# A change to a kernel

A Trainium2 kernel in raw Bass. Each change is traced through the code before it is run; then its result is given, and at the end why.

## The inputs

From the reference program:

~~~python
kernel_name = 'mk_decoder_postln_d1_seqx_r2_31b922'
~~~

The reference program's inputs, by name, type and shape:

~~~text
x: float32 [16, 224, 512]
ctx_2048: float32 [16, 750, 1024]
mask_BxS2_if0: int32 [16, 750]
L0_attn_norm_w: float32 [512]
L0_attn_in_proj_w: float32 [2048, 512]
L0_attn_conv_w: float32 [1024, 4]
L0_attn_conv_b: float32 [1024]
L0_attn_x_proj_w: float32 [64, 1024]
L0_attn_dt_proj_w: float32 [1024, 32]
L0_attn_dt_proj_b: float32 [1024]
L0_attn_A_log: float32 [1024, 16]
L0_attn_Dp: float32 [1024]
L0_attn_out_proj_w: float32 [512, 1024]
L0_xattn_W_in: float32 [512, 512]
L0_xattn_b_in: float32 [512]
L0_xattn_g_res: float32 [512]
L0_xattn_g_init: float32 [1024]
L0_ffn_Wr: float32 [512, 8]
L0_ffn_W1: float32 [8, 512, 2048]
L0_ffn_W2: float32 [8, 2048, 512]
~~~

## The kernel

This version passes the check below. Parts that the changes do not touch are left out, as marked.

~~~python
def build_decoder(nc, t):
    from contextlib import ExitStack
    import concourse.bass as bass
    from concourse import mybir
    fp32, fp32r, i32 = mybir.dt.float32, mybir.dt.float32r, mybir.dt.int32
    ALU, ACT, AX = mybir.AluOpType, mybir.ActivationFunctionType, mybir.AxisListType.X
    NB, L, D = t["x"].shape
    P = 128
    H = L // 2
    DC = D // P
    DI = t["w_out"].shape[0]
    KB = DI // P
    PAIRS = KB // 2
    NS = t["a_log"].shape[1] // KB
    R = t["w_dt"].shape[0] - 1
    DCTX = t["ctx"].shape[2]
    PL = t["patch_lens"].shape[1]
    E, _, F = t["w1"].shape
# ... lines 19 to 24 left out
    QN = 4
    Q = NS // QN
    SLOTS = KB * Q
    SUB = QN * L
# ... lines 29 to 36 left out
    with ctx:
        def sb(name, shape, dt=fp32):
            return ctx.enter_context(nc.sbuf_tensor(name, shape, dt))
        def sem(name):
            return ctx.enter_context(nc.semaphore(name))
        def dram(name, shape, dt=fp32):
            return nc.dram_tensor(name, shape, dt, kind="Internal").ap()
        plan, size = {}, [0]
# ... lines 45 to 60 left out
        ident, ones = const(P), const(P)
        before = const(H)
# ... lines 63 to 65 left out
        token0, s_iota = const(2 * NB).rearrange("p (b h) -> p b h", b=NB), const(2)
        s_back, s_from = const(2), const(2)
        eps, neg_depool, eps_sq, one_row = const(1), const(1), const(1), const(1)
        w_dt = sb("w_dt_sb", [R + 1, DI])
# ... lines 70 to 77 left out
        norm_w, g_res = part(DC), part(DC)
# ... lines 79 to 84 left out
        mask = sb("mask", [H, 2, NB])
# ... lines 86 to 92 left out
        slot_i = sb("slot_i", [H, 2], i32)
        before_n = sb("before_n", [H, E])
        mst = sb("mst", [H, 6])
# ... lines 96 to 101 stand in the diff
        bc = flat("bc").rearrange("p (w n l) -> p w n l", w=2, n=NS)
        u = flat("u").rearrange("p (k n l) -> p k n l", k=4, n=QN)
        u_flat = flat("u").rearrange("p (k m) -> p k m", k=4)
        delta = flat("delta").rearrange("p (k l) -> p k l", k=KB)
        dx = flat("dx").rearrange("p (k l) -> p k l", k=KB)
# ... lines 107 to 111 left out
        sp3 = flat("sp3").rearrange("p (i k l) -> p i k l", i=2, k=2)
        w_in = flat("w_in").rearrange("p (c e) -> p c e", c=DC)
# ... lines 114 to 116 left out
        diag = flat("diag").rearrange("p (k m) -> p k m", k=KB)
        x_res = flat("x_res").rearrange("p (h d) -> p h d", h=2)
        r = flat("r").rearrange("p (h d) -> p h d", h=2)
# ... lines 120 to 129 stand in the diff
        moe_at = [0]
        def moe(name, n):
            moe_at[0] += n
# ... lines 133 to 135 left out
        NW = DC * GF * P
        for g in range(NG):
            with nc.sbuf_tensor(f"weights{g}", [P, 2 * NW], fp32) as as_loaded:
                pass
# ... lines 140 to 143 left out
            EARLY += moe_at[0] <= plan["gate"][0]
        xe_hi, xe_lo = [moe(f"xe_{part}", DC * CAP).rearrange("p (c n) -> p c n", c=DC) for part in ("hi", "lo")]
        HR = 4
        h_hi, h_lo = [moe(f"hidden_{part}", HR * CAP).rearrange("p (f n) -> p f n", f=HR) for part in ("hi", "lo")]
        xrow = [moe(f"xrow{k}", CM * ROW).rearrange("p (m d) -> p m d", m=CM) for k in range(2)]
        res = [moe(f"res{m}", D)[0:H] for m in range(CM)]
        oT = moe("results_T", DC * CAP).rearrange("p (c n) -> p c n", c=DC)
# ... lines 151 to 158 stand in the diff
        wb = [ctx.enter_context(nc.psum_tensor(f"work{i}", [P, 512], fp32)) for i in range(2)]
# ... lines 160 to 171 stand in the diff
            "xT_loaded", "sq_ready", "lnv_ready", "rinv_ready", "xn_ready"))
        w_full = [sem(f"work_full{k}") for k in range(4)]
        w_free = [sem(f"work_free{k}") for k in range(4)]
        tap_ready, cv_step, conv_done, xc_ready, gate_ready = map(sem, ("tap_ready", "conv_step", "conv_done", "xc_ready", "gate_ready"))
        bc_stored = sem("bc_stored")
        bc_loaded = [sem(f"bc_loaded{q}") for q in range(Q)]
        sp_step, sp_ready, dl_step, delta_done = map(sem, (
            "softplus_step", "softplus_ready", "delta_step", "delta_done"))
        decay_ready, u_ready, scan_done, p_ready, pooled_ready, sum_done, y_done = map(sem, (
            "decay_ready", "u_ready", "scan_done", "p_ready", "pooled_ready", "sum_done", "y_done"))
        x_res_loaded, ctx_loaded, ctx_step, ctx_ready = map(sem, ("x_res_loaded", "ctx_loaded", "ctx_step", "ctx_ready"))
        mask_taken, g_exp = map(sem, ("mask_taken", "depool_exp"))
        mv_step, n1_step, n2_step, normed, token_set, hx_ready, out0_ready, out0_stored = map(sem, (
            "moments_step", "norm1_step", "norm2_step", "rows_normalised", "token_set", "hx_ready", "out0_ready", "out0_stored"))
        rt_step, ex_ready, scattered = map(sem, ("router_step", "router_exp_ready", "rows_scattered"))
        row_loaded = [sem("row_loaded0"), sem("row_loaded1")]
        w_loaded = [sem(f"weights_loaded{g}") for g in range(NG)]
        w_hi, w1_split, w2_split = map(sem, ("weights_hi", "w1_split", "w2_split"))
        t_full, t_hi, t_split, h_full, hid_hi, hid_split, h_used, o_full, o_copied, b_full, o_free = map(sem, (
            "xeT_full", "xeT_hi", "xeT_split", "hidden_full", "hidden_hi", "hidden_split", "hidden_used", "o_full", "o_copied", "rows_back", "o_free"))
        mm_step, me_step, ids_ready = map(sem, ("moe_moments_step", "moe_rstd_step", "ids_ready"))
        out_scattered = [sem("out_scattered0"), sem("out_scattered1")]
        wait_kept = sem("wait_kept")
        def need(eng, s, value):
            if not isinstance(value, int) or value > 0:
                eng.wait_ge(s, value)
        def apart(eng):
            eng.sem_inc(wait_kept, 1)
        JOB_BANK = {"xi0": 0, "xi1": 1, "xi2": 0, "xi3": 1, "tx0": 1, "tx1": 1, "rt": 0, "rank": 1, "xp": 0, "out0": 0,
                    "out1": 1, "dt0": 0, "dt1": 0, "dt2": 1, "dt3": 1, "z0": 1, "z1": 0, "z2": 1, "z3": 0, "t0": 1, "t1": 0,
                    "plug": 1, "ssq": 0, "xatt0": 1, "xatt1": 1}
        PE_AT = {"xi0.0": 0, "xi0.1": 0.01, "xi1.0": 0.02, "xi1.1": 0.03, "xi2.0": 2, "xi2.1": 2.01, "tx0": 3, "tx1": 3.01,
                 "rt": 3.02, "xi3.0": 3.03, "xi3.1": 3.04, "out0.0": 4, "out0.1": 7, "out0.2": 7.01, "out0.3": 7.02,
                 "out1.0": 8, "out1.1": 10, "out1.2": 10.01, "out1.3": 10.02, "xp": 11, "dt0": 11.01, "t0": 12, "rank": 14,
                 "dt1": 15, "z0.0": 16, "z0.1": 16.01, "z1.0": 16.02, "z1.1": 16.03, "plug": 16.04, "z2.0": 20,
                 "z2.1": 20.01, "z3.0": 20.02, "z3.1": 20.03, "dt2": 21, "t1": 23, "dt3": 24, "ssq": 24.01, "xatt0.0": 27,
                 "xatt0.1": 27.01, "xatt0.2": 28, "xatt1.0": 29, "xatt1.1": 29.01, "xatt1.2": 29.02}
        ACT_AT = {"norm2.0": 0, "tap0": 3, "tap1": 3.01, "norm2.1": 4, "tap2": 4.01, "tx0": 5, "tx1": 5.01, "tap3": 8,
                  "drop0": 10, "drop1": 10.01, "silu": 11, "hx0": 13, "xp": 15, "sq0": 15.01, "exp": 16, "t0": 16.01,
                  "sp0": 16.02, "sp1": 18, "z0": 19, "sq1": 19.01, "depool": 20, "z1": 21, "hx1": 23, "z2": 24, "z3": 24.01,
                  "sp2": 25, "square": 26, "t1": 26.01, "sp3": 27, "logs": 30}
        DVE_AT = {"norm21.0": 1, "norm21.1": 2, "norm21.2": 3, "conv0.1": 3.01, "conv0.2": 3.02, "conv0.3": 3.03,
                  "conv1.1": 3.04, "conv1.2": 3.05, "conv1.3": 3.06, "conv2.1": 4, "conv2.2": 4.01, "conv2.3": 4.02,
                  "best.0": 6, "best.1": 6.01, "best.2": 6.02, "best.3": 6.03, "best.4": 6.04, "gate3": 8, "conv3.1": 10,
                  "conv3.2": 10.01, "conv3.3": 10.02, "res0.0": 10.03, "res0.1": 10.04, "res0.2": 12, "gate0": 13,
                  "w_xa": 14, "res1.0": 14.01, "res1.1": 14.02, "mask": 15, "corr0": 16, "chance.0": 17, "chance.1": 17.01,
                  "slots.0": 17.02, "slots.1": 17.03, "slots.2": 17.04, "slots.3": 17.05, "res1.2": 18, "corr1": 18.01,
                  "patches": 20, "gate1": 23, "corr2": 25, "corr3": 27, "gate2": 29, "norm20.0": 30, "norm20.1": 30.01,
# ... lines 220 to 230 stand in the diff
        DVE_DRAIN = in_order("""norm21.0 mask gate3 norm21.1 norm21.2 res0.0 patches res0.1 res0.2 res1.0 res1.1 res1.2 best.0
                                best.1 best.2 best.3 best.4 chance.0 chance.1 slots.0 slots.1 slots.2 slots.3 norm20.0 norm20.1
                                norm20.2""")
        POOL_DRAIN = in_order("""ctx scatter""")
        FIRST_PART = lambda at, job: at[job if job in at else job + ".0"]
        BANKS = tuple(tuple(sorted((j for j in JOB_BANK if JOB_BANK[j] == k), key=lambda j: FIRST_PART(PE_AT, j))) for k in range(4))
        AHEAD = {"ssq": 2, "xi0": 1, "xi1": 1, "xi2": 1, "xi3": 1, "xp": 1, "dt0": 1, "dt1": 1, "dt2": 1, "dt3": 1,
                 "z0": 1, "z1": 1, "z2": 1, "z3": 1,
# ... lines 239 to 242 left out
        jobs_of = {s: [[n for n in names if 0 <= s + AHEAD[n] < NB] for names in BANKS] for s in range(FIRST, NB + 2)}
        first_jobs = sorted(sum(jobs_of[-1], []), key=lambda j: FIRST_PART(PE_FIRST, j))
        jobs_of[-1] = [first_jobs[k::4] for k in range(4)]
        for s in (NB, NB + 1):
# ... lines 247 to 249 left out
        for s in range(FIRST, NB + 2):
            base_of[s + 1] = [n + len(names) for n, names in zip(base_of[s], jobs_of[s])]
        def job(step, name):
            k = bank_of[name]
            if isinstance(step, int):
# ... lines 255 to 285 left out
        def run_steps(eng, body):
# ... lines 287 to 291 left out
            for s in range(LAST - 3, NB + 2):
                body(s, s % 2)
        assert (LAST - 3 - FULL0) % 2 == 0
        def woven(side, main, scan, after=None):
            due = next(side, NEVER)
            for s in range(SLOTS):
                if scan:
# ... lines 299 to 301 left out
                if scan and after:
# ... lines 303 to 305 left out
        def together(at, *parts):
            due = [next(part, None) for part in parts]
            while any(due):
                first = min((i for i, name in enumerate(due) if name), key=lambda i: at[due[i]])
                yield at[due[first]]
                due[first] = next(parts[first], None)
        decays = [ring[:, 0, 0:SUB], ring[:, 1, 0:SUB]]
        block = ctx.enter_context(nc.Block())
        @block.sync
        def _(sp):
            sp.dma_start(cst[:], t["cst"]).then_inc(s_cst, 16)
            sp.dma_start(pl_i, t["patch_lens"]).then_inc(s_pl, 16)
            sp.dma_start(xT, t["xT"].rearrange("(c p) n -> p c n", p=P)[:, :, 0:L]).then_inc(xT_loaded, 16)
            sp.dma_start(small[:], t["small"]).then_inc(s_small, 16)
            for half, landed in ((0, s_win), (1, s_winz)):
# ... lines 321 to 332 stand in the diff
            sp.dma_start(decay[H:H + 1, 0, :].rearrange("p (h l) -> p h l", h=2), t["cst"][0:2, P:P + H].unsqueeze(0)
                         ).then_inc(s_wrest, 16)
            sp.dma_start(w_xa, t["w_xa"].rearrange("(c p) d -> p c d", p=P)).then_inc(s_wrest, 16)
            sp.dma_start(w_out, t["w_out"].rearrange("(k p) d -> p k d", p=P)).then_inc(s_wrest, 16)
            sp.dma_start(wr[:], t["wr"].rearrange("(c p) e -> p c e", p=P)).then_inc(s_wrest, 16)
            sp.dma_start(g_bc[:], t["g_init"].partition_broadcast(H)).then_inc(s_wrest, 16)
            def body(b, par):
                pre, pro, scan, epi, tail = stages(b)
                nxt = b + 1
                if pro:
                    job_copied(sp, b, "xp")
                    apart(sp)
                    for q in range(Q):
                        need(sp, bc_loaded[q], b * 32)
                    sp.dma_start(bc_dram[1 - par], dbl[2 * R:3 * R, :]).then_inc(bc_stored, 16)
                if scan:
                    if epi:
                        job_copied(sp, b, "out1")
                        apart(sp)
                    sp.dma_start(x_res[0:H], t["x"].rearrange("b (h p) d -> b p h d", p=H)[b]).then_inc(x_res_loaded, 16)
# ... lines 353 to 360 stand in the diff
                            apart(sp)
                            product_made(sp, b, SLOTS - Q + q)
                        for w in range(2):
                            rows = bc_dram[1 - par, w * NS + q * QN:w * NS + (q + 1) * QN, :]
                            sp.dma_start(bc[:, w, q * QN:(q + 1) * QN, :], rows.partition_broadcast(P)
                                         ).then_inc(bc_loaded[q], 16)
                if scan:
                    if epi:
                        k, n = job(b, "xatt1")
                        sp.wait_ge(w_full[k], n + 1)
                        apart(sp)
                    sp.dma_start(ctxt[0:H], t["ctx"][:, 0:L, :].rearrange("b (c p) d -> b p c d", p=H)[b]).then_inc(ctx_loaded, 16)
                if pre:
                    if not isinstance(b, int) or b + 3 < NB:
                        sp.wait_ge(xn_ready, b + 3)
                        apart(sp)
# ... lines 377 to 379 left out
                if isinstance(b, int) and b == 0:
                    sp.wait_ge(s_pat, 2)
                    sp.dma_start(xe_dram.rearrange("(m q) d -> q m d", q=H),
                                 x2e[:, 0:1, :].to_broadcast([H, E * CM, ROW])).then_inc(s_prefill, 16)
# ... lines 384 to 404 left out
            sp.wait_ge(sum_done, NB * SLOTS)
            sp.wait_ge(out0_stored, NB * 32 - 32)
            for g in range(EARLY):
                load_weights(0, g)
            sp.wait_ge(scattered, NB * 32)
            sp.wait_ge(out0_stored, NB * 32)
# ... lines 411 to 420 left out
            sp.wait_ge(out0_stored, NB * 32)
        @block.scalar
        def _(act):
            nc.scalar.preload_act_table_set(EXP_SET)
            act.wait_ge(s_small, 16)
# ... lines 426 to 429 left out
            act.wait_ge(s_cst, 16)
            def hx_rows(e, h):
# ... lines 432 to 442 left out
                nc.scalar.activation(hx[0:H, h], r[0:H, h], ACT.Identity, scale=v[:, 3:4], bias=v[:, 5:6]).then_inc(hx_ready, 1)
# ... lines 444 to 463 left out
            def dropped_rows(e, h):
                v = ln[:, 2 + h]
                act.wait_ge(n2_step, e * 14 + (7 * h + 7))
                nc.scalar.activation(hx[0:H, h], r[0:H, h], ACT.Identity, scale=v[:, 7:8], bias=v[:, 8:9]).then_inc(out0_ready, 1)
                act.wait_ge(out0_ready, e * 2 + (h + 1))
                act.dma_start(out_rows[bass.ds(e * L + h * H, H), :], hx[0:H, h]).then_inc(out0_stored, 16)
# ... lines 470 to 479 left out
            def logs(b):
                pre, pro = stages(b)[0:2]
# ... lines 482 to 497 left out
            def context_squares(e, j):
                if j == 0:
                    act.wait_ge(ctx_loaded, e * 16 + 16)
                for half in (1, 0):
                    nc.scalar.activation(ctxt[0:H, j, D:2 * D], ctxt[0:H, j, half * D:half * D + D], ACT.Square,
                                         accum_out=cs[:, j, half:half + 1]).then_inc(ctx_step, 1)
                    act.wait_ge(ctx_step, e * 11 + (4 * j + 2 - half))
# ... lines 505 to 526 left out
            def gates(b, par):
                pre, pro, scan = stages(b)[0:3]
# ... lines 529 to 545 left out
            def side(b, par):
                pre, pro, scan, epi, tail = stages(b)
                nxt, e, e2 = b + 1, b - 1, b - 2
                first = isinstance(b, int) and b == -1
                def weights():
                    yield "w_z"
                    act.wait_ge(s_winz, 16 * DC)
                    for c in range(DC):
                        nc.scalar.activation(w_in[:, c, DI:2 * DI], w_in[:, c, DI:2 * DI], ACT.Copy, scale=norm_w[:, c:c + 1]).then_inc(s_wz, 1)
                    yield "skip"
                    for k in range(KB):
                        nc.scalar.activation(diag[:, k, :], ident, ACT.Copy, scale=d_skip[:, k:k + 1]).then_inc(s_diag, 1)
# ... lines 558 to 595 left out
                def residuals():
                    for h in range(2):
                        yield f"hx{h}"
                        hx_rows(e, h)
                def context():
# ... lines 601 to 609 left out
                def next_rows():
                    yield "square"
                    act.wait_ge(xT_loaded, (b + 2) * 16 + 16)
                    if pro:
                        k, n = job(b, "z3")
                        act.wait_ge(w_full[k], n + 1)
                    nc.scalar.activation(xn, xT, ACT.Square).then_inc(sq_ready, 1)
                def logarithms():
                    yield "logs"
                    logs(b)
                return together(ACT_FIRST if first else ACT_DRAIN if not scan and not pre else ACT_AT, *(part() for part, there in (
                    (rows, tail), (routing, tail), (dropped, tail), (taps, pro), (silus, pro or scan), (channels, pro), (steps, pro),
                    (gate_inputs, pro), (residuals, epi), (context, epi), (depool, epi), (next_rows, pre), (logarithms, pre or pro),
                    (weights, first)) if there))
            def body(b, par):
                def main(s):
                    k, q = s // Q, s % Q
                    if s - 2 in POOLED:
                        act.wait_ge(scan_done, b * SLOTS + (s - 1))
                    else:
# ... lines 630 to 635 stand in the diff
                                                    scale=a_neg[:, n:n + 1])
                    last.then_inc(decay_ready, 1)
                woven(side(b, par), main, stages(b)[2])
                if isinstance(b, int) and b == 1:
                    act.wait_ge(s_prefill, 16)
            run_steps(act, body)
            def split_weights(e, g, k):
                if k == 0:
                    act.wait_ge(w_loaded[g], e * 32 + 32)
                nc.scalar.activation(r32((w1_hi, w2_hi)[k][g]), (w1, w2)[k][g], ACT.Copy).then_inc(w_hi, 1)
# ... lines 646 to 650 left out
            def copy_results(e):
                for c in (0, 2):
                    act.wait_ge(o_full, e * DC + (c + 1))
                    if c == 0 and (not isinstance(e, int) or e > 0):
                        act.wait_ge(b_full, e * CM)
                    nc.scalar.activation(oT[:, c, :], o_bank[c][:, 0:CAP], ACT.Copy).then_inc(o_copied, 1)
            def take_rows(e):
                for m in range(CM):
                    act.wait_ge(t_full, e * CM + (m + 1))
                    nc.scalar.activation(r32(xe_hi[:, :, m * H:(m + 1) * H]), t_bank[m % 2][:, 0:DC * H].rearrange("p (c n) -> p c n", c=DC),
                                         ACT.Copy).then_inc(t_hi, 1)
            def expert(e, last=False):
                later = not isinstance(e, int) or e > 0
                if later:
                    copy_results(e - 1)
                for f in range(FK):
# ... lines 667 to 673 left out
                    nc.scalar.activation(r32(h_hi[:, f % HR, :]), h_bank[f % 2][:, 0:CAP], ACT.Relu).then_inc(hid_hi, 1)
# ... lines 675 to 692 left out
                norm3(E - 1, m)
        @block.gpsimd
        def _(pool):
# ... lines 696 to 703 stand in the diff
                nc.gpsimd.tensor_tensor(delta[:, k], relu, w1p[:, k], ALU.add).then_inc(dl_step, 1)
                pool.wait_ge(dl_step, n + 2)
                nc.gpsimd.tensor_tensor(dx[:, k], delta[:, k], xc[:, par, k], ALU.mult).then_inc(dl_step, 1)
                pool.wait_ge(dl_step, n + 3)
                apart(pool)
                nc.gpsimd.memset(delta[:, k, 0:1], BIG_STEP).then_inc(delta_done, 1)
            def side(b, par):
                pre, pro, scan, epi, tail = stages(b)
# ... lines 712 to 719 left out
                def scatter():
# ... lines 721 to 725 left out
                    apart(pool)
# ... lines 727 to 731 left out
                def context():
                    yield "ctx"
                    pool.wait_ge(ctx_step, e * 11 + 8)
                    if isinstance(b, int) and b == 1:
                        pool.wait_ge(s_wrest, 16 * 8)
                    v = ctxt[0:H, :, 0:D]
                    nc.gpsimd.tensor_tensor(v, v, g_bc[:].unsqueeze(1).to_broadcast([H, 2, D]), ALU.mult).then_inc(ctx_ready, 1)
                def next_rows():
                    yield "xn"
                    pool.wait_ge(rinv_ready, b + 3)
                    nc.gpsimd.tensor_tensor(xn, xT, rinv[:, 1:2, :].to_broadcast([P, DC, L]), ALU.mult).then_inc(xn_ready, 1)
                return together(POOL_DRAIN if not scan and not pre else POOL_AT, *(part() for part, there in (
                    (late_steps, scan), (first_steps, pro), (scatter, tail), (context, epi), (next_rows, pre)) if there))
            def body(b, par):
# ... lines 746 to 751 stand in the diff
                        pool.wait_ge(delta_done, b * 4 + (s // (2 * Q) + 1))
                    nc.gpsimd.tensor_tensor(u[:, s % 4], dx[:, k:k + 1, :].to_broadcast([P, QN, L]),
                                            bc[:, 0, q * QN:(q + 1) * QN, :], ALU.mult).then_inc(u_ready, 1)
                    if s - 2 in POOLED:
                        q = (s - 2) % Q
                        pool.wait_ge(scan_done, b * SLOTS + (s - 1))
                        nc.gpsimd.tensor_tensor(u[:, (s - 2) % 4], u[:, (s - 2) % 4], bc[:, 1, q * QN:(q + 1) * QN, :], ALU.mult
# ... lines 759 to 761 left out
            pool.wait_ge(out0_stored, NB * 32)
            def expert(e, par):
                pool.wait_ge(ids_ready, e + 1)
                for m in range(CM):
                    pool.wait_ge(mm_step, e * (3 * CM) + (3 * m + 3))
                    apart(pool)
                    nc.gpsimd.indirect_dma_start(
                        out=out_rows, out_offset=bass.IndirectOffsetOnAxis(ap=ids[:, par, m:m + 1], axis=0),
                        in_=res[m], in_offset=None, bounds_check=NB * L - 1, oob_is_err=False,
# ... lines 771 to 775 left out
        def _(dve):
            step = [0]
            def pl(ins):
                step[0] += 1
                ins.then_inc(s_plstep, 1)
                dve.wait_ge(s_plstep, step[0])
# ... lines 782 to 785 left out
            nc.vector.memset(pl_z, 0.0)
            dve.wait_ge(s_pl, 16)
            pl(nc.vector.tensor_copy(pl_w, pl_i))
# ... lines 789 to 808 stand in the diff
                job_copied(dve, step_of, name)
                nc.vector.bn_stats(st[:], r[0:H, h]).then_inc(mv_step, 1)
                yield f"{piece}.2"
                dve.wait_ge(mv_step, n + 1)
                apart(dve)
                nc.vector.bn_aggr(ln[:, k, 0:2], st[:]).then_inc(mv_step, 1)
            def layer_norm2(step_of, e, h):
# ... lines 816 to 819 left out
                nc.vector.scalar_tensor_tensor(r[0:H, h], r[0:H, h], ln[:, h, 7:8], bank[0:H, 0:D], ALU.mult, ALU.add).then_inc(free, 1)
                yield from moments(e, 2 + h, h, step_of, f"xatt{h}", f"norm2{h}")
            def gated(b, par, j):
# ... lines 823 to 826 left out
                nc.vector.tensor_tensor(v, v, yb[j % 2][:, 0:2 * L].rearrange("p (k l) -> p k l", k=2), ALU.mult).then_inc(y_done, 1)
            def conv(b, par, j):
                nxt = b + 1
                n = nxt * 16 + 4 * j
                for tap in range(1, 4):
# ... lines 832 to 835 left out
                    for i in range(2):
# ... lines 837 to 840 left out
                        ins = nc.vector.scalar_tensor_tensor(x, bank[:, i * L:(i + 1) * L - tap], conv_w[:, k, 3 - tap:4 - tap], x, ALU.mult, ALU.add)
                        ins.then_inc(cv_step if tap < 3 else (conv_done, free)[i], 1)
            def correction(step, tt, j):
                bank, free = job_full(dve, step, f"dt{j}")
                dve.wait_ge(sp_step, tt * 12 + (3 * j + 3))
# ... lines 846 to 848 left out
            def residual(b, e, h):
# ... lines 850 to 853 left out
                nc.vector.scalar_tensor_tensor(r[0:H, h], x_res[0:H, h], 2.0, bank[0:H, 0:D], ALU.mult, ALU.add).then_inc(free, 1)
                yield from moments(e, h, h, b, f"out{h}", f"res{h}")
            def best_expert(b, e2, n):
# ... lines 857 to 859 left out
                logits, at_best, place, first = both(0), both(1), both(2), bank[0:H, 6 * E:6 * E + 2]
# ... lines 861 to 867 left out
                nc.vector.scalar_tensor_tensor(place, at_best, -float(E), iota_e8[0:H], ALU.mult, ALU.add).then_inc(rt_step, 1)
                yield "best.3"
                dve.wait_ge(rt_step, n + 3)
                nc.vector.tensor_reduce(first, place, AX, ALU.min).then_inc(rt_step, 1)
                yield "best.4"
                dve.wait_ge(rt_step, n + 4)
                nc.vector.tensor_tensor(onehot[:], iota_e[0:H], first.unsqueeze(2).to_broadcast([H, 2, E]), ALU.is_equal).then_inc(rt_step, 1)
                nc.vector.tensor_scalar(rt[:, 1, :], first, float(CAP), None, ALU.mult).then_inc(rt_step, 1)
# ... lines 876 to 884 left out
            def slots_of(b, n):
# ... lines 886 to 889 left out
                nc.vector.tensor_tensor(own, onehot[:], both(0), ALU.mult).then_inc(rt_step, 1)
# ... lines 891 to 896 left out
                nc.vector.tensor_scalar(place[:, 1], place[:, 0], float(CAP), NO_SLOT, ALU.is_ge, ALU.mult).then_inc(rt_step, 1)
# ... lines 898 to 901 left out
            def patches(b, e):
                bank, free = job_full(dve, b, "plug")
                dve.wait_ge(g_exp, e + 1)
                for c in range(2):
                    last = nc.vector.scalar_tensor_tensor(decay[0:H, c], bank[0:H, 0:L], s_from[0:H, c:c + 1], decay[0:H, c],
                                                          ALU.is_ge, ALU.mult)
                last.then_inc(free, 1)
            def side(b, par):
                pre, pro, scan, epi, tail = stages(b)
                e, e2 = b - 1, b - 2
                n = e2 * 13
                first = isinstance(b, int) and b == -1
                def masks():
                    yield "mask"
                    if isinstance(b, int) and b == 1:
                        dve.wait_ge(s_mask, MASKS)
                    nc.vector.tensor_copy(mask_b[:], mask[:, :, bass.ds(e, 1)].rearrange("p c o -> p (c o)")).then_inc(mask_taken, 1)
# ... lines 919 to 938 left out
                def corrections():
                    for j in range(PAIRS):
# ... lines 941 to 949 stand in the diff
                    for c in range(DC):
                        nc.vector.tensor_scalar(w_xa[:, c, :], w_xa[:, c, :], g_res[:, c:c + 1], None, ALU.mult).then_inc(s_wxa, 1)
                def patched():
                    yield "patches"
# ... lines 954 to 960 stand in the diff
                    g = b * SLOTS + (s + 1)
                    if s < Q:
# ... lines 963 to 967 left out
                    nc.vector.tensor_tensor_scan(states, h, u_flat[:, s % 4, :], 0.0, ALU.mult, ALU.add).then_inc(scan_done, 1)
                def product(s):
# ... lines 970 to 975 left out
                    nc.vector.tensor_tensor(u[:, s % 4], h.rearrange("p (n l) -> p n l", n=QN), bc[:, 1, q * QN:(q + 1) * QN, :],
                                            ALU.mult).then_inc(p_ready, 1)
                woven(side(b, par), main, stages(b)[2], product)
                if isinstance(b, int) and b == 1:
                    dve.wait_ge(s_prefill, 16)
            run_steps(dve, body)
            def split_weights(e, g, k):
                w, hi, lo, ready = ((w1[g], w1_hi[g], w1_lo[g], w1_split), (w2[g], w2_hi[g], w2_lo[g], w2_split))[k]
                dve.wait_ge(w_hi, e * (2 * NG) + (2 * g + k + 1))
                nc.vector.tensor_tensor(r32(lo), w, hi, ALU.subtract).then_inc(ready, 1)
            def take_rows(e, par):
                if not isinstance(e, int) or e >= 2:
                    for k in range(2):
                        dve.wait_ge(out_scattered[k], e * (8 * CM) - 8 * CM)
                    apart(dve)
# ... lines 991 to 1003 left out
            def residual3(e, par, rows):
                for m in rows:
# ... lines 1006 to 1008 left out
                    nc.vector.scalar_tensor_tensor(res[m], t_bank[m % 2][0:H, 0:D], xrow[par][0:H, m, D:D + 1], xrow[par][0:H, m, 0:D],
                                                   ALU.mult, ALU.add).then_inc(o_free, 1)
# ... lines 1011 to 1016 left out
            def norm3(e, m):
                dve.wait_ge(me_step, e * (2 * CM) + (2 * m + 2))
                nc.vector.tensor_scalar(res[m], res[m], mln[:, 0:1], mln[:, 3:4], ALU.subtract, ALU.mult).then_inc(mm_step, 1)
# ... lines 1020 to 1056 left out
        def _(pe):
            def start_job(step, name):
                k, n = job(step, name)
                if isinstance(step, int) and step == NB and k >= 2 and name == jobs_of[NB][k][0]:
                    pe.wait_ge(y_done, NB * PAIRS)
# ... lines 1062 to 1068 left out
            def in_project(step, name, j, half):
                yield name + ".0"
                if name == "xi0":
                    pe.wait_ge(xn_ready, step + 2)
                    if isinstance(step, int) and step == -1:
                        pe.wait_ge(s_wxi, DC)
# ... lines 1075 to 1122 left out
            def patches_to_here(b, e):
                bank, full = start_job(b, "plug")
                pe.wait_ge(mask_taken, e + 1)
                for c in range(2):
                    last = nc.tensor.matmul(bank[0:H, 0:L], mask_b[:, c:c + 1].to_broadcast([H, H]), upto[0:H, c, :],
# ... lines 1128 to 1137 left out
            def ranks(b, e2):
                bank, full = start_job(b, "rank")
                pe.wait_ge(rt_step, e2 * 13 + 5)
                cols = bank[0:H, 0:3 * E].rearrange("p (i e) -> p i e", i=3)
                nc.tensor.matmul(cols, ident[0:H, 0:H], before_n[:].unsqueeze(1).to_broadcast([H, 3, E]), start=True, stop=False)
# ... lines 1143 to 1154 stand in the diff
            def squares(b):
                bank, full = start_job(b, "ssq")
                pe.wait_ge(sq_ready, b + 3)
# ... lines 1158 to 1160 left out
            def side(b, par):
                pre, pro, scan, epi, tail = stages(b)
                nxt, e, e2 = b + 1, b - 1, b - 2
                def inputs():
                    for j in range(PAIRS):
                        yield from in_project(b, f"xi{j}", j, 0)
# ... lines 1167 to 1172 stand in the diff
                    for j in range(PAIRS):
                        yield f"dt{j}"
                        dt_project(b, j)
# ... lines 1176 to 1190 left out
                def context():
                    for h in range(2):
                        yield f"t{h}"
                        pe.wait_ge(hx_ready, e * 2 + (h + 1))
                        transposes(b, f"t{h}", hx[0:H, h])
                    for h in range(2):
                        yield from cross(b, h)
                def next_rows():
                    yield "ssq"
# ... lines 1200 to 1206 stand in the diff
                    o = yb[(k // 2) % 2][:, (k % 2) * L:(k % 2 + 1) * L]
                    if q == 0:
                        if s == 0:
                            if isinstance(b, int) and b == 0:
                                pe.wait_ge(s_diag, KB)
                            pe.wait_ge(xc_ready, b + 1)
                        if isinstance(b, int) and b == 0 and k in (0, 2):
                            pe.wait_ge(w_free[2 + k // 2], len(jobs_of[-1][2 + k // 2]))
                        if k % 2 == 0:
                            need(pe, y_done, b * PAIRS + (k // 2 - 1))
                        nc.tensor.matmul(o, diag[:, k, :], xc[:, par, k, :], start=True, stop=False)
                    product_made(pe, b, s)
                    for i in range(QN):
                        last = nc.tensor.matmul(o, ident, u[:, s % 4, i, :], start=False, stop=(q == Q - 1 and i == QN - 1))
                    last.then_inc(sum_done, 1)
                woven(side(b, par), main, stages(b)[2])
            pe.wait_ge(s_cst, 16)
            run_steps(pe, body)
            def three_passes(out, pairs, first, stop):
                n = 3 * len(pairs)
                k = 0
                for lhs, lhs_lo, rhs, rhs_lo in pairs:
                    for a, b in ((lhs, rhs), (lhs, rhs_lo), (lhs_lo, rhs)):
                        last = nc.tensor.matmul(out, r32(a), r32(b), start=(first and k == 0), stop=(stop and k == n - 1))
                        k += 1
                return last
            def hidden(e, f):
# ... lines 1234 to 1236 left out
                if f >= 2 or not isinstance(e, int) or e > 0:
# ... lines 1238 to 1296 left out
def kernel(**inputs):
# ... lines 1298 to 1302 left out
    NB, L, D = g["x"].shape
    P, H, E, R = 128, L // 2, g["L0_ffn_Wr"].shape[1], g["L0_attn_dt_proj_w"].shape[1]
# ... lines 1305 to 1348 left out
~~~

## The check

Each version is built for the chip and then run in the instruction-level simulator with its race detector on. The run must end, and the outputs must be finite and agree with the reference within bounds. A version can fail by a data race, a semaphore race, a deadlock, NaN or inf, wrong values, a read of memory that it has not written, or a refusal by the build. The simulator fills memory that was never written with NaN and refuses most reads of bytes that still belong to an earlier tile.

## Change 1, to the kernel above

~~~diff
--- before.py
+++ after.py
@@ -96,6 +96,11 @@
         mln = sb("mln", [H, 4])
         with nc.sbuf_tensor("arena", [P, size[0]], fp32) as arena:
             pass
+        pl_z = arena[0:NB, plan["hx"][0]:plan["hx"][0] + PL]
+        with nc.sbuf_tensor("before_patch_rows", [P, plan["r"][0]], fp32), nc.sbuf_tensor("patch_rows", [P, PL + NB], fp32) as patch_rows:
+            pass
+        pl_r, pl_one = patch_rows[0:NB, 0:PL], patch_rows[0:NB, PL:PL + NB]
+        assert PL + NB <= plan["r"][1] and PL <= plan["hx"][1] and PL <= SUB
         def flat(name):
             o, n = plan[name]
             return arena[:, o:o + n]
@@ -120,10 +125,6 @@
         hx = flat("hx").rearrange("p (h d) -> p h d", h=2)
         hT = flat("hT").rearrange("p (h c l) -> p h c l", h=2, c=DC)
         ctxt = flat("ctx").rearrange("p (c d) -> p c d", c=2)
-        HB = NB // 2
-        bidx_bc = [arena[0:H, plan[n][0]:plan[n][0] + HB * PL].rearrange("p (b j) -> p b j", b=HB)
-                   for n in ("bc", "x_res")]
-        assert HB * PL <= plan["bc"][1] and plan["x_res"][0] + HB * PL <= size[0]
         bidx_eq = [arena[0:H, plan["u"][0] + i * PL:plan["u"][0] + (i + 1) * PL] for i in (1, 2)]
         pl_i = arena[0:NB, plan["u"][0]:plan["u"][0] + PL].bitcast(i32)
         MASKS = 2 * NB
@@ -151,8 +152,7 @@
         assert moe_at[0] <= size[0] and EARLY and HR == GF and NW == GF * D
         r32 = lambda ap: ap.bitcast(fp32r)
         ids = sb("ids", [H, 2, CM], i32)
-        pl_f = arena[0:NB, plan["dx"][0]:plan["dx"][0] + PL]
-        pl_z = arena[0:NB, plan["dx"][0] + PL:plan["dx"][0] + 2 * PL]
+        pl_f = arena[0:NB, plan["u"][0] + 3 * SUB:plan["u"][0] + 3 * SUB + PL]
         pl_w = arena[0:NB, plan["u"][0]:plan["u"][0] + PL]
         ring = ctx.enter_context(nc.psum_tensor("ring", [P, 2, 1024], fp32))
         yb = [ctx.enter_context(nc.psum_tensor(f"y{i}", [P, 512], fp32)) for i in range(2)]
@@ -160,12 +160,11 @@
         o_bank = [ring[:, 0, 0:512], ring[:, 0, 512:1024], ring[:, 1, 0:512], ring[:, 1, 512:1024]]
         job_bank, h_bank, t_bank = wb + yb, wb, yb
         bc_dram = dram("bc_rows", (2, 2 * NS, L))
-        bidx_dram = dram("bidx_rows", (NB, PL))
         xe_dram = dram("expert_rows", (E * CAP, ROW))
         out_rows = t["out"].rearrange("b l d -> (b l) d")
-        s_cst, s_small, s_win, s_winz, s_wrest, s_pl, s_bidx, s_bidx_bc, s_prefill = map(sem, (
-            "cst_loaded", "small_loaded", "w_in_loaded", "w_in_z_loaded", "rest_loaded", "patch_lens_loaded", "bidx_stored",
-            "bidx_loaded", "slots_prefilled"))
+        s_cst, s_small, s_win, s_winz, s_wrest, s_pl, s_bidx, s_prefill = map(sem, (
+            "cst_loaded", "small_loaded", "w_in_loaded", "w_in_z_loaded", "rest_loaded", "patch_lens_loaded", "bidx_full",
+            "slots_prefilled"))
         s_pat, s_plstep, s_mask, s_wxi, s_wz, s_diag, s_wxa, s_a0, s_aneg = map(sem, (
             "prefill_pattern", "patch_step", "mask_ready", "w_xi_scaled", "w_z_scaled", "skip_ready", "w_xa_scaled", "a_exp", "a_ready"))
         xT_loaded, sq_ready, lnv_ready, rinv_ready, xn_ready = map(sem, (
@@ -220,11 +219,13 @@
                   "norm20.2": 30.02}
         POOL_AT = {"delta1": 4, "delta2": 4.01, "delta3": 11, "scatter": 19, "ctx": 20, "delta0": 31, "xn": 32}
         in_order = lambda names: {name: k for k, name in enumerate(names.split())}
-        PE_FIRST = in_order("""xi0.0 xi0.1 xi1.0 xi1.1 xi2.0 xi2.1 xi3.0 xi3.1 z0.0 z0.1 z1.0 z1.1 z2.0 z2.1 z3.0 z3.1 xp dt0 dt1
-                               dt2 dt3 ssq""")
-        ACT_FIRST = in_order("""w_z skip tap0 tap1 tap2 tap3 z0 z1 z2 silu xp square z3 sp0 sp1 sp2 sp3 logs""")
-        DVE_FIRST = in_order("""conv0.1 conv0.2 conv0.3 conv1.1 conv1.2 conv1.3 conv2.1 conv2.2 conv2.3 conv3.1 conv3.2 conv3.3
-                                masks0 masks1 masks2 masks3 masks4 masks5 masks6 masks7 corr0 corr1 corr2 corr3""")
+        PE_FIRST = in_order("""bidx0 bidx1 xi0.0 xi0.1 xi1.0 bidx2 xi1.1 bidx3 xi2.0 xi2.1 xi3.0 xi3.1 bidx4 z0.0 z0.1 z1.0 bidx5 z1.1
+                               xp bidx8 bidx9 dt0 dt1 bidx10 dt2 dt3 bidx11 ssq bidx12 bidx13 z2.0 z2.1 bidx14 z3.0 z3.1
+                               bidx15""")
+        ACT_FIRST = in_order("""w_z tap0 tap1 tap2 tap3 silu z0 z1 square skip xp sp0 sp1 sp2 sp3 logs z2 z3""")
+        DVE_FIRST = in_order("""w_xi masks0 masks1 conv0.1 conv0.2 conv0.3 masks2 conv1.1 conv1.2 conv1.3 conv2.1 conv2.2 conv2.3 conv3.1
+                                conv3.2 conv3.3 masks3 masks4 masks5 masks6 masks7 masks8 masks9 masks10 masks11 corr0 corr1
+                                masks12 corr2 masks13 corr3 masks14 masks15""")
         PE_DRAIN = in_order("""out0.0 out0.1 tx0 plug out0.2 out0.3 out1.0 out1.1 out1.2 out1.3 tx1 rt t0 rank t1 xatt0.0 xatt0.1
                                xatt0.2 xatt1.0 xatt1.1 xatt1.2""")
         ACT_DRAIN = in_order("""norm2.0 drop0 tx0 norm2.1 drop1 sq0 sq1 depool tx1 hx0 t0 hx1 t1 exp""")
@@ -321,12 +322,6 @@
                 for c in range(DC):
                     sp.dma_start(w_in[:, c, half * DI:(half + 1) * DI], t["w_in"][c * P:(c + 1) * P, half * DI:(half + 1) * DI]
                                  ).then_inc(landed, 16)
-            sp.wait_ge(s_plstep, 4)
-            sp.dma_start(bidx_dram, pl_f).then_inc(s_bidx, 16)
-            sp.wait_ge(s_bidx, 16)
-            for half in range(2):
-                sp.dma_start(bidx_bc[half], bidx_dram[half * HB:(half + 1) * HB, :].partition_broadcast(H)
-                             ).then_inc(s_bidx_bc, 16)
             sp.dma_start(w_x, t["w_x"].rearrange("(k p) r -> p k r", p=P)).then_inc(s_wrest, 16)
             sp.dma_start(w_dt[:], t["w_dt"]).then_inc(s_wrest, 16)
             sp.dma_start(ctxt[H:H + 1, 0, 0:D], t["b_in"]).then_inc(s_wrest, 16)
@@ -353,8 +348,6 @@
                 if pro:
                     sp.wait_ge(bc_stored, nxt * 16 + 16)
                     apart(sp)
-                    if not scan:
-                        sp.wait_ge(s_mask, MASKS)
                     for q in range(Q):
                         if scan:
                             sp.wait_ge(u_ready, b * SLOTS + (SLOTS - Q + q + 1))
@@ -630,6 +623,8 @@
                         product_made(act, b, s - 2)
                     if s % (2 * Q) == 0:
                         act.wait_ge(delta_done, b * 4 + (s // (2 * Q) + 1))
+                    if isinstance(b, int) and b == 0 and s == 0:
+                        act.wait_ge(s_mask, MASKS)
                     for i in range(QN):
                         n = k * NS + q * QN + i
                         last = nc.scalar.activation(decays[s % 2][:, i * L:(i + 1) * L], delta[:, k, :], ACT.Exp,
@@ -696,8 +691,6 @@
             def make_delta(tt, j, par):
                 n, k = tt * 12 + 3 * j, slice(2 * j, 2 * j + 2)
                 relu, corr = (delta[:, k], dx[:, k]) if j < PAIRS - 1 else (sp3[:, 0], sp3[:, 1])
-                if isinstance(tt, int) and tt == 0 and j == 0:
-                    pool.wait_ge(s_bidx_bc, 32)
                 pool.wait_ge(sp_ready, tt * 2 + (j // 2 + 1))
                 nc.gpsimd.tensor_tensor(w1p[:, k], w1p[:, k], corr, ALU.subtract).then_inc(dl_step, 1)
                 pool.wait_ge(dl_step, n + 1)
@@ -746,6 +739,8 @@
                 def main(s):
                     k, q = s // Q, s % Q
                     need(pool, sum_done, b * SLOTS + (s - 3))
+                    if isinstance(b, int) and b == 0 and s == 0:
+                        pool.wait_ge(s_mask, MASKS)
                     if s < Q:
                         pool.wait_ge(bc_loaded[q], b * 32 + 32)
                     if s % (2 * Q) == 0:
@@ -789,20 +784,16 @@
             pl(nc.vector.tensor_tensor_scan(pl_f, pl_w, pl_z, -1.0, ALU.add, ALU.add))
             pl(nc.vector.tensor_scalar(pl_w, pl_f, 0.0, float(L), ALU.is_lt, ALU.mult))
             pl(nc.vector.tensor_tensor(pl_f, pl_f, pl_w, ALU.add))
+            pl(nc.vector.tensor_scalar(r32(pl_r), pl_f, float(L), -1.0, ALU.min, ALU.max))
             dve.wait_ge(s_small, 16)
             dve.wait_ge(s_cst, 16)
-            dve.wait_ge(s_win, 16 * DC)
-            for c in range(DC):
-                nc.vector.tensor_scalar(w_in[:, c, 0:DI], w_in[:, c, 0:DI], norm_w[:, c:c + 1], None, ALU.mult).then_inc(s_wxi, 1)
-            def patch_masks(g):
-                if g == 0:
-                    dve.wait_ge(s_bidx_bc, 32)
-                    dve.wait_ge(s_bidx, 16)
-                for b in range(g * NB // 8, (g + 1) * NB // 8):
-                    for c in range(2):
-                        need(dve, s_mask, 2 * b + c - 1)
-                        nc.vector.tensor_scalar(bidx_eq[c], bidx_bc[b // HB][:, b % HB, :], s_iota[0:H, c:c + 1], None,
-                                                ALU.is_equal, ALU.max, accum_out=mask[:, c, b:b + 1]).then_inc(s_mask, 1)
+            nc.vector.tensor_copy(r32(pl_one), ident[0:NB, 0:NB]).then_inc(s_plstep, 1)
+            def patch_masks(b):
+                dve.wait_ge(s_bidx, b + 1)
+                for c in range(2):
+                    need(dve, s_mask, 2 * b + c - 1)
+                    nc.vector.tensor_scalar(bidx_eq[c], ring[0:H, b % 2, 0:PL], s_iota[0:H, c:c + 1], None,
+                                            ALU.is_equal, ALU.max, accum_out=mask[:, c, b:b + 1]).then_inc(s_mask, 1)
             def moments(e, k, h, step_of, name, piece):
                 n = e * 8 + 2 * k
                 yield f"{piece}.1"
@@ -941,9 +932,14 @@
                         yield f"corr{j}"
                         correction(b, b + 1, j)
                 def all_masks():
-                    for g in range(8):
+                    for g in range(NB):
                         yield f"masks{g}"
                         patch_masks(g)
+                def first_weights():
+                    yield "w_xi"
+                    dve.wait_ge(s_win, 16 * DC)
+                    for c in range(DC):
+                        nc.vector.tensor_scalar(w_in[:, c, 0:DI], w_in[:, c, 0:DI], norm_w[:, c:c + 1], None, ALU.mult).then_inc(s_wxi, 1)
                 def context_weights():
                     yield "w_xa"
                     dve.wait_ge(s_wrest, 16 * 8)
@@ -954,7 +950,7 @@
                     patches(b, e)
                 return together(DVE_FIRST if first else DVE_DRAIN if not scan and not pre else DVE_AT, *(part() for part, there in (
                     (masks, epi), (last_gate, epi), (gates, scan), (rows, tail), (convolutions, pro), (routing, tail), (residuals, epi),
-                    (corrections, pro), (patched, epi), (all_masks, first), (context_weights, isinstance(b, int) and b == 0)) if there))
+                    (corrections, pro), (patched, epi), (all_masks, first), (first_weights, first), (context_weights, isinstance(b, int) and b == 0)) if there))
             def body(b, par):
                 def main(s):
                     q = s % Q
@@ -1143,12 +1139,24 @@
                 nc.tensor.matmul(cols[:, 0:2], before[0:H, :], onehot[:], start=False, stop=False)
                 nc.tensor.matmul(cols[:, 1:3], ones[0:H, 0:H], onehot[:, 0:1, :].to_broadcast([H, 2, E]), start=False, stop=False)
                 nc.tensor.matmul(cols[:, 2], ones[0:H, 0:H], onehot[:, 1], start=False, stop=True).then_inc(full, 1)
+            def patch_row(b):
+                if b == 0:
+                    pe.wait_ge(s_plstep, 6)
+                need(pe, s_mask, 2 * b - 2)
+                apart(pe)
+                for lo in range(0, PL, 512):
+                    hi = min(lo + 512, PL)
+                    last = nc.tensor.matmul(ring[0:H, b % 2, lo:hi], r32(pl_one[:, b:b + 1]).to_broadcast([NB, H]), r32(pl_r[:, lo:hi]),
+                                            start=True, stop=True)
+                last.then_inc(s_bidx, 1)
             def channels(b, nxt, par):
                 bank, full = start_job(b, "xp")
                 if isinstance(b, int) and b == -1:
                     pe.wait_ge(s_wrest, 16 * 8)
                 pe.wait_ge(xc_ready, nxt + 1)
                 for k in range(KB):
+                    if isinstance(b, int) and b == -1 and k in (3, 6):
+                        patch_row(5 + k // 3)
                     last = nc.tensor.matmul(bank[0:3 * R, 0:L], w_x[:, k, :], xc[:, 1 - par, k, :],
                                             start=(k == 0), stop=(k == KB - 1))
                 last.then_inc(full, 1)
@@ -1167,6 +1175,11 @@
                 def gate_inputs():
                     for j in range(PAIRS):
                         yield from in_project(b, f"z{j}", j, 1)
+                def patch_rows():
+                    for k in range(NB):
+                        if k not in (6, 7):
+                            yield f"bidx{k}"
+                            patch_row(k)
                 def steps():
                     yield "xp"
                     channels(b, nxt, par)
@@ -1200,7 +1213,7 @@
                     squares(b)
                 return together(PE_FIRST if pro and not scan else PE_DRAIN if not scan and not pre else PE_AT, *(part() for part, there in (
                     (inputs, pro), (gate_inputs, pro), (steps, pro), (routing, tail), (outputs, epi), (patches, epi),
-                    (context, epi), (next_rows, pre)) if there))
+                    (context, epi), (next_rows, pre), (patch_rows, isinstance(b, int) and b == -1)) if there))
             def body(b, par):
                 def main(s):
                     k, q = s // Q, s % Q
~~~

### Trace

1. The hunks in order.
- Arena: `pl_z` moves to the start of `hx`. `pl_r` and `pl_one` become a `patch_rows` tensor laid over `r`.
- `bidx_bc` is deleted. `pl_f` moves from `dx` to `u + 3*SUB`.
- `bidx_dram` and `s_bidx_bc` are deleted, and `s_bidx` is renamed "bidx_full".
- `PE_FIRST`, `ACT_FIRST` and `DVE_FIRST` are reordered. PE gains `bidx*` pieces, DVE gains `w_xi` and `masks8..15`.
- sync: the store and broadcast of the indices go, and so does the `s_mask` wait before the first `bc` loads.
- scalar and gpsimd: a wait `s_mask >= MASKS` is added at b=0, s=0. gpsimd loses its `s_bidx_bc` wait.
- vector: a clamp into `pl_r`, a copy into `pl_one`, `patch_masks(b)` reading `ring[0:H, b % 2, 0:PL]`, and `first_weights` as a side piece.
- tensor: `patch_row(b)` writes `ring`. Rows 6 and 7 sit inside `channels`, the others in `patch_rows`.

2. Does the small setup have the right count? sync formerly waited `s_plstep >= 4`, so four `pl` steps preceded the store. The new clamp makes five, and `nc.vector.tensor_copy(r32(pl_one), ident[0:NB, 0:NB]).then_inc(s_plstep, 1)` makes six. `pe.wait_ge(s_plstep, 6)` matches. `ident` is read after `dve.wait_ge(s_cst, 16)`, so its bytes have landed.

3. Do the new arena views overlap while alive? `pl_w` is at u+0..PL, `bidx_eq` at u+PL..3PL, and `pl_f` at u+3*SUB. With `PL <= SUB` asserted, these are disjoint. `pl_r` and `pl_one` fit in `r` by `PL + NB <= plan["r"][1]`, and `patch_rows` follows a pad of `plan["r"][0]`, the offset of `r` in the arena. `r` is first written by the residual pieces, which need `epi`. Other users of the plan's offsets are partly left out.

4. Does the ring handshake hold? Row 0 goes to ring half 0 and `need(pe, s_mask, -2)` emits nothing. Row 1 goes to half 1 with value 0, again no wait. Row 2 returns to half 0 and waits `s_mask >= 2`, which is both masks of row 0. Row 15 waits 28, which is rows 0..13. On DVE, mask b waits `s_bidx >= b+1`, one increment per row, carried by the last matmul. The Trainium skill's TensorE page says matmuls complete in program order, so that one increment covers the row's pieces. ScalarE's first `decays` write into `ring` at b=0 now waits for all `MASKS`. The halves are separate banks: `[P, 2, 1024]` fp32 gives two 2 KiB banks per half, and the 512-column split keeps each matmul in one bank.

5. Is row order on PE monotone? `PE_FIRST` has bidx0..5, then `xp` (k=3 gives `patch_row(6)`, k=6 gives `patch_row(7)`), then bidx8..15. Row numbers rise, so the counts of `s_bidx` stay aligned with rows.

6. Do the masks and conv pieces block one another? PE: bidx2 needs masks0, which DVE issues right after `w_xi`; bidx3 needs masks1. bidx4 needs masks2, after conv0. bidx5 needs masks3, after conv3, whose xi3 is already issued. Row 6 needs masks4, which needs bidx4. Row 7 needs masks5, which needs bidx5. bidx8 needs masks6 and bidx9 needs masks7, both fed inside `xp`. This chain advances.

7. Does the reorder of step -1 keep the remaining cross-engine waits satisfiable? The first jobs sorted by the new `PE_FIRST` are xi0 xi1 xi2 xi3 z0 z1 xp dt0 dt1 dt2 dt3 ssq z2 z3. `first_jobs[k::4]` gives bank 0: xi0, z0, dt1, z2; bank 1: xi1, z1, dt2, z3; bank 2: xi2, xp, dt3; bank 3: xi3, dt0, ssq. On PE, `z2` and `z3` now come after `ssq`; formerly they preceded `xp`, and `ssq` came last.

8. ScalarE's `next_rows` is unchanged:
`if pro:` / `k, n = job(b, "z3")` / `act.wait_ge(w_full[k], n + 1)` / `nc.scalar.activation(xn, xT, ACT.Square).then_inc(sq_ready, 1)`.
At b=-1 `pro` holds, because the xi jobs have `AHEAD` 1, and `pre` holds, because `ssq` has `AHEAD` 2. So the square at step -1 waits until PE has finished z3. The wait has a purpose: the square overwrites `xn`, which the z projections read.

9. What must PE pass before z3? `squares(b)` is `pe.wait_ge(sq_ready, b + 3)`, so `sq_ready >= 2` at b=-1. Step -2 produces one square and step -1 the second. The second is the very instruction that waits for z3. In `together`, `ssq` has a smaller place in `PE_FIRST` than `z2.0` or `z3.0`, so PE issues `ssq` first. PE waits for the square, and the square waits for z3 behind `ssq` in PE's stream: a cycle.

10. Is there an escape through ScalarE's order? `ACT_FIRST` is now "w_z tap0 ... silu z0 z1 square skip xp sp0 ...". `square` stands before `xp`, so ScalarE blocks even before it copies the `xp` result. The dt jobs on PE rest on that copy (the body of `dt_project` is left out), so PE probably stops already at dt0. Even with that unseen line aside, `ssq` against z3 closes the cycle.

11. Could `job(-1, "z3")` name something already full? Part of `job` is left out, but it returns a bank and that job's place in it. z3 is fourth in bank 1, after xi1, z1 and dt2, so the wait is for four fills. Only three can occur before z3 itself, and dt2 needs ScalarE's later pieces. No other increment raises that count. In the old order z3 was filled before `xp`, `ssq` was last, and ScalarE's `square` came after `xp`, so the same wait was satisfiable. The steady tables also keep z3 (20.02) before `ssq` (24.01).

12. Would something else show earlier? The mask rows before this point are ordered as in step 4. Removing sync's `s_mask` wait is matched by the freed `bidx_bc` in `bc`, so those loads no longer overwrite anything the masks read. Pool's new wait guards `u`, where `bidx_eq` and the `pl_*` tiles lie. No race is found before the block.

13. Weighing: the handshakes of the new rows close. The reordering of `ssq`, `square`, z2 and z3 at step -1 makes a circular wait on every schedule: PE's `ssq` needs `sq_ready` 2, and ScalarE's `square` needs z3 full. The forecast is a deadlock in the prologue step.

Verdict before the run: it deadlocks (chance of passing: 4 in 100).

### Result

The version deadlocked.

~~~text
DeadlockException: Deadlock detected!
simulate(): machine quiescent with 28 timeline(s) still parked — deadlock:
  core 0 I-4235: parked on SemWait { wait: SyncWait { sync_type: semaphore, id: 141, ant_name: Some("softplus_ready"), wait_mode: sem_ge_imm, wait_value: Some(1), wait_reg: None }, receive_overhead_ns: 35 }
  core 0 I-5792: parked on SemWait { wait: SyncWait { sync_type: semaphore, id: 106, ant_name: Some("bidx_full"), wait_mode: sem_ge_imm, wait_value: Some(11), wait_reg: None }, receive_overhead_ns: 11 }
  core 0 I-676: parked on SemWait { wait: SyncWait { sync_type: semaphore, id: 123, ant_name: Some("work_full1"), wait_mode: sem_ge_imm, wait_value: Some(4), wait_reg: None }, receive_overhead_ns: 8 }
[cut]
~~~

## Trying a fix

Steps 7 to 11 found it: `work_full1` at 4 is ScalarE's `square` waiting for z3, fourth in bank 1. `bidx_full` at 11 is row 10, queued after dt0 and dt1; `softplus_ready` at 1 is GpSimd. PE likely stands at dt0, as step 10 says. The list is cut. Projections must precede `square`, and their copies the softplus pieces.

~~~diff
--- before.py
+++ after.py
@@ -221,7 +221,7 @@
         in_order = lambda names: {name: k for k, name in enumerate(names.split())}
         PE_FIRST = in_order("""bidx0 bidx1 xi0.0 xi0.1 xi1.0 bidx2 xi1.1 bidx3 xi2.0 xi2.1 xi3.0 xi3.1 bidx4 z0.0 z0.1 z1.0 bidx5 z1.1
-                               xp bidx8 bidx9 dt0 dt1 bidx10 dt2 dt3 bidx11 ssq bidx12 bidx13 z2.0 z2.1 bidx14 z3.0 z3.1
+                               z2.0 z2.1 z3.0 z3.1 xp bidx8 bidx9 dt0 dt1 bidx10 dt2 dt3 bidx11 ssq bidx12 bidx13 bidx14
                                bidx15""")
-        ACT_FIRST = in_order("""w_z tap0 tap1 tap2 tap3 silu z0 z1 square skip xp sp0 sp1 sp2 sp3 logs z2 z3""")
+        ACT_FIRST = in_order("""w_z tap0 tap1 tap2 tap3 silu z0 z1 z2 xp square z3 skip sp0 sp1 sp2 sp3 logs""")
         DVE_FIRST = in_order("""w_xi masks0 masks1 conv0.1 conv0.2 conv0.3 masks2 conv1.1 conv1.2 conv1.3 conv2.1 conv2.2 conv2.3 conv3.1
                                 conv3.2 conv3.3 masks3 masks4 masks5 masks6 masks7 masks8 masks9 masks10 masks11 corr0 corr1
~~~

The banks become xi0 z0 xp dt3, xi1 z1 dt0 ssq, xi2 z2 dt1 and xi3 z3 dt2, as before the change. PE fills z3 before `xp`, so `square` proceeds; z2 and z3 are copied before the dt jobs behind them are needed. `ssq` needs corr0, hence masks11, and `bidx11` precedes it on PE. The row order stays rising. The left-out bodies and a race in the new arena views or ring reads remain the risk, so a pass is likely but not sure. Chance of passing: 80 in 100.

The patched version passed the check.

The run confirms that this order of the prologue tables finishes and agrees with the reference; the patched version was not run on a chip. It cures the cycle and gives up the late z2 and z3 projections and copies. No run tests the two tables apart.

"and their copies the softplus pieces" is too strong: with z2 ahead of dt1 and z3 ahead of dt2 in their banks, each copy has to come only before the softplus piece that reads the dt job behind it. From the printed waits, both could stay late with `ssq` after `z3.1` and `square` between `sp3` and `logs`; that is untested, and the bodies of the softplus pieces and of `logs` are left out. `dt0` as PE's place rests on the left-out `dt_project`.

## Why change 1 failed

The deciding rule comes from the code: each engine meets its waits in the order of its table, so nothing that PE must issue before z3 may need `square` itself or a piece that ScalarE holds behind it. The kernel before change 1 carries the same `square` wait. There PE issued z3 before `xp`, and ScalarE ran `xp` before `square`. The cycle needs only semaphores, so a chip would hang too; not run.

The trace in hindsight. The forecast of a deadlock was right. Step 8 decided it by finding that `square` waits for z3, and step 10 named the likely place where PE stops. Step 11's count of four fills holds.

Steps 9 and 13 rest on a cycle that is in the code but did not stop this run. Step 9's "PE waits for the square" did not happen at `ssq`, though step 13's "PE's `ssq` needs `sq_ready` 2" is true of the code. DVE still waited for row 10, which PE issues ahead of `ssq`, so PE never reached `ssq`.

Step 10 rested on the left-out body of `dt_project`; the parked wait for row 10 shows that row 9 was filled, which puts PE at dt0 or dt1 without saying which. Step 12 is wrong in one detail that changes nothing here: of the `pl_*` tiles, `pl_z` lies in `hx`, and `pl_r` and `pl_one` lie over `r`, not in `u`. The trace named no second fault, and the patched version showed none.

To carry over. When a change reorders per-engine issue tables, take each wait on another engine's job, such as `square` on `z3`, and check that nothing the producer must issue before that job needs, directly or through another engine, the waiting piece or anything queued behind it.
